# A change to a kernel

A Trainium2 kernel in Tile. Each change is traced through the code before it is run; then its result is given, and at the end why.

## The kernel

This version passes the check below.

~~~python
from contextlib import ExitStack
import concourse.bass as bass
import concourse.tile as tile
from concourse import mybir
from concourse.masks import make_identity
from concourse._compat import with_exitstack
F32 = mybir.dt.float32
I32 = mybir.dt.int32
AF = mybir.ActivationFunctionType
ALU = mybir.AluOpType
AX = mybir.AxisListType
PSUM = bass.MemoryType.PSUM
@with_exitstack
def kernel_body(
    ctx: ExitStack,
    tc: tile.TileContext,
    x: bass.AP,
    codes: bass.AP,
    stream: bass.AP,
    Wq: bass.AP,
    Wk: bass.AP,
    Wv: bass.AP,
    Wp: bass.AP,
    bp: bass.AP,
    cW1: bass.AP,
    cb1: bass.AP,
    cW2: bass.AP,
    cb2: bass.AP,
    mW1: bass.AP,
    mb1: bass.AP,
    mW2: bass.AP,
    mb2: bass.AP,
    W_down: bass.AP,
    b_down: bass.AP,
    W_up: bass.AP,
    b_up: bass.AP,
    ln_w: bass.AP,
    ln_b: bass.AP,
    out: bass.AP,
):
    nc = tc.nc
    B, T, V = x.shape
    HID = cW1.shape[1]
    E, _, BN = W_down.shape
    P = 128
    NT = T // P
    NV = V // P
    NH = HID // P
    HB = NH // 4
    NB = BN // P
    SCALE = float(V) ** -0.5
    EPS = 1e-5
    const = ctx.enter_context(tc.tile_pool(name="const", bufs=1))
    wpool = ctx.enter_context(tc.tile_pool(name="weights", bufs=12))
    apool = ctx.enter_context(tc.tile_pool(name="acts", bufs=10))
    xpool = ctx.enter_context(tc.tile_pool(name="xin", bufs=4))
    rpool = ctx.enter_context(tc.tile_pool(name="rows", bufs=6))
    hpool = ctx.enter_context(tc.tile_pool(name="hid", bufs=3))
    small = ctx.enter_context(tc.tile_pool(name="small", bufs=4))
    ps_acc = ctx.enter_context(tc.tile_pool(name="ps_acc", bufs=4, space=PSUM))
    ps_mm = ctx.enter_context(tc.tile_pool(name="ps_mm", bufs=4, space=PSUM))
    def act(name):
        return apool.tile([P, 4, 512], F32, tag="act", name=name)
    def acc_bank(name):
        return ps_acc.tile([P, 512], F32, tag="acc", name=name)
    def mm_bank(name):
        return ps_mm.tile([P, 512], F32, tag="mm", name=name)
    def weight(eng, src, name):
        w = wpool.tile([P, 4, 512], F32, tag="w", name=name)
        eng.dma_start(out=w, in_=src.rearrange("(c p) n -> p c n", p=P))
        return w
    def load_x(b, what):
        rows = []
        for t in range(NT):
            xn = xpool.tile([P, V], F32, tag="x", name=f"x{what}_{b}_{t}")
            nc.sync.dma_start(out=xn, in_=x[b, t * P : (t + 1) * P, :])
            rows.append(xn)
        return rows
    evacs = [0]
    def evacuate(dst, src):
        evacs[0] += 1
        if evacs[0] % 2:
            nc.vector.tensor_copy(dst, src)
        else:
            nc.scalar.copy(dst, src)
    ident = const.tile([P, P], F32, name="ident")
    make_identity(nc, ident)
    x_rows = load_x(0, "a")
    wq = weight(nc.scalar, Wq, "wq")
    wk = weight(nc.scalar, Wk, "wk")
    wv = weight(nc.scalar, Wv, "wv")
    wp = weight(nc.scalar, Wp, "wp")
    bias_src = (bp, cb1, cb2, mb1, mb2)
    counts = [v.shape[0] // P for v in bias_src]
    nbias = sum(counts)
    bias_rows = const.tile([nbias, P], F32, name="bias_rows")
    at = 0
    for v, n in zip(bias_src, counts):
        nc.scalar.dma_start(
            out=bias_rows[at : at + n, :], in_=v.rearrange("(c p) -> c p", p=P)
        )
        at += n
    bias_ps = mm_bank("bias_ps")
    nc.tensor.transpose(bias_ps[:, :nbias], bias_rows, ident[:nbias, :nbias])
    bias = const.tile([P, nbias], F32, name="bias")
    nc.vector.tensor_copy(bias, bias_ps[:, :nbias])
    starts = [sum(counts[:i]) for i in range(len(counts))]
    bp_c, cb1_c, cb2_c, mb1_c, mb2_c = (
        bias[:, s : s + n] for s, n in zip(starts, counts)
    )
    pos_i = const.tile([P, NV], I32, name="pos_i")
    nc.gpsimd.iota(pos_i, pattern=[[P, NV]], base=0, channel_multiplier=1)
    pos = const.tile([P, NV], F32, name="pos")
    nc.vector.tensor_copy(pos, pos_i)
    code_i = const.tile([P, B], I32, name="code_i")
    nc.scalar.dma_start(out=code_i, in_=codes.partition_broadcast(P))
    code = const.tile([P, B], F32, name="code")
    nc.vector.tensor_copy(code, code_i)
    target = const.tile([P, B, NV], F32, name="target")
    for b in range(B):
        nc.vector.tensor_scalar(target[:, b, :], pos, code[:, b : b + 1], None, ALU.is_equal)
        nc.vector.tensor_add(target[:, b, :], target[:, b, :], cb2_c)
    str_i = const.tile([P, B], I32, name="str_i")
    nc.scalar.dma_start(out=str_i, in_=stream.partition_broadcast(P))
    ex = const.tile([P, B], F32, name="ex")
    nc.vector.tensor_copy(ex, str_i)
    wrap = const.tile([P, B], F32, name="wrap")
    nc.vector.tensor_scalar(wrap, ex, 0.0, float(E), ALU.is_lt, ALU.mult)
    nc.vector.tensor_add(ex, ex, wrap)
    nc.vector.tensor_scalar(ex, ex, 0.0, float(E - 1), ALU.max, ALU.min)
    ex_v = const.tile([P, B], F32, name="ex_v")
    nc.vector.tensor_scalar(ex_v, ex, float(V), None, ALU.mult)
    ex_bn = const.tile([P, B], F32, name="ex_bn")
    nc.vector.tensor_scalar(ex_bn, ex, float(BN), None, ALU.mult)
    idx_e = const.tile([P, B], I32, name="idx_e")
    nc.vector.tensor_copy(idx_e, ex)
    idx_d = const.tile([P, B, NV], I32, name="idx_d")
    idx_u = const.tile([P, B, NB], I32, name="idx_u")
    for b in range(B):
        nc.vector.tensor_scalar(idx_d[:, b, :], pos, ex_v[:, b : b + 1], None, ALU.add)
        nc.vector.tensor_scalar(idx_u[:, b, :], pos[:, :NB], ex_bn[:, b : b + 1], None, ALU.add)
    eps = const.tile([P, 1], F32, name="eps")
    nc.vector.memset(eps, EPS)
    c1, c2 = [], []
    for j in range(HB):
        cols = slice(j * 512, (j + 1) * 512)
        c1.append([weight(nc.gpsimd, cW1[:, cols], f"c1_{j}")])
        c2.append(weight(nc.gpsimd, cW2[cols, :], f"c2_{j}"))
    def project(w, src, dst):
        for d in range(NV):
            ps = acc_bank("proj")
            for c in range(NV):
                nc.tensor.matmul(
                    ps,
                    lhsT=w[:, c, d * P : (d + 1) * P],
                    rhs=src[:, c, :],
                    start=(c == 0),
                    stop=(c == NV - 1),
                )
            evacuate(dst[:, d, :], ps)
    def qkv(b, rows):
        xT = act(f"xT_{b}")
        for d in range(NV):
            ps = mm_bank("xT_ps")
            for t in range(NT):
                nc.tensor.transpose(
                    ps[:, t * P : (t + 1) * P], rows[t][:, d * P : (d + 1) * P], ident
                )
            evacuate(xT[:, d, :], ps)
        q = act(f"q_{b}")
        project(wq, xT, q)
        k = act(f"k_{b}")
        project(wk, xT, k)
        v = act(f"v_{b}")
        for t in range(NT):
            ps = acc_bank("v_ps")
            for c in range(NV):
                nc.tensor.matmul(
                    ps,
                    lhsT=xT[:, c, t * P : (t + 1) * P],
                    rhs=wv[:, c, :],
                    start=(c == 0),
                    stop=(c == NV - 1),
                )
            evacuate(v[:, t, :], ps)
        return q, k, v
    def softmax(b, q, k):
        rows = []
        for t in range(NT):
            ps = mm_bank("scores")
            for c in range(NV):
                nc.tensor.matmul(
                    ps,
                    lhsT=q[:, c, t * P : (t + 1) * P],
                    rhs=k[:, c, :],
                    start=(c == 0),
                    stop=(c == NV - 1),
                )
            top = small.tile([P, 1], F32, name="top")
            nc.vector.tensor_reduce(top, ps, AX.X, ALU.max)
            low = small.tile([P, 1], F32, name="low")
            nc.vector.tensor_scalar(low, top, -SCALE, None, ALU.mult)
            p = rpool.tile([P, T], F32, tag="row", name=f"p_{b}_{t}")
            total = small.tile([P, 1], F32, name="total")
            nc.scalar.activation(p, ps, AF.Exp, bias=low, scale=SCALE, accum_out=total)
            inv = small.tile([P, 1], F32, name="inv")
            nc.vector.reciprocal(inv, total)
            nc.vector.tensor_scalar(p, p, inv, None, ALU.mult)
            rows.append(p)
        return rows
    def attend(b, rows, v):
        pT = act(f"pT_{b}")
        for s in range(NT):
            ps = mm_bank("pT_ps")
            for t in range(NT):
                nc.tensor.transpose(
                    ps[:, t * P : (t + 1) * P], rows[t][:, s * P : (s + 1) * P], ident
                )
            evacuate(pT[:, s, :], ps)
        pre = act(f"pre_{b}")
        project(v, pT, pre)
        attn = act(f"attn_{b}")
        for d in range(NV):
            ps = acc_bank("attn_ps")
            for c in range(NV):
                nc.tensor.matmul(
                    ps,
                    lhsT=wp[:, c, d * P : (d + 1) * P],
                    rhs=pre[:, c, :],
                    start=(c == 0),
                    stop=(c == NV - 1),
                )
            nc.vector.tensor_scalar(attn[:, d, :], ps, bp_c[:, d : d + 1], None, ALU.add)
        return attn
    attn = []
    q, k, v = qkv(0, x_rows)
    for b in range(B):
        if b + 1 < B:
            x_rows = load_x(b + 1, "a")
        p_rows = softmax(b, q, k)
        v_b = v
        if b + 1 < B:
            q, k, v = qkv(b + 1, x_rows)
        attn.append(attend(b, p_rows, v_b))
    def hidden(w1, cb, srcs, b, h, name):
        ps = mm_bank(f"{name}_ps")
        j, r = divmod(h, 4)
        steps = [(w, s, c) for w, s in zip(w1[j], srcs) for c in range(NV)]
        for i, (w, s, c) in enumerate(steps):
            nc.tensor.matmul(
                ps,
                lhsT=w[:, c, r * P : (r + 1) * P],
                rhs=s[:, c, :],
                start=(i == 0),
                stop=(i == len(steps) - 1),
            )
        hT = hpool.tile([P, T], F32, tag="h", name=f"{name}_{b}_{h}")
        nc.scalar.activation(hT, ps, AF.Gelu, bias=cb[:, h : h + 1])
        return hT
    def gather_out(accs, w2, h, hT, stop):
        j, r = divmod(h, 4)
        for d in range(NV):
            nc.tensor.matmul(
                accs[d],
                lhsT=w2[j][:, r, d * P : (d + 1) * P],
                rhs=hT,
                start=(h == 0),
                stop=stop and h == NH - 1,
            )
    cms = []
    steps = [(b, h) for b in range(B) for h in range(NH)]
    ahead = hidden(c1, cb1_c, (attn[0],), 0, 0, "c")
    for i, (b, h) in enumerate(steps):
        hT = ahead
        if i + 1 < len(steps):
            nb, nh = steps[i + 1]
            ahead = hidden(c1, cb1_c, (attn[nb],), nb, nh, "c")
        if h == 0:
            accs = [acc_bank(f"cacc_{d}") for d in range(NV)]
        gather_out(accs, c2, h, hT, True)
        if h == NH - 1:
            cms_b = act(f"cms_{b}")
            for d in range(NV):
                nc.vector.tensor_scalar(
                    cms_b[:, d, :], accs[d], target[:, b, d : d + 1], None, ALU.add
                )
            cms.append(cms_b)
    m1, m2 = [], []
    for j in range(HB):
        cols = slice(j * 512, (j + 1) * 512)
        m1.append(
            [
                weight(nc.gpsimd, mW1[:V, cols], f"m1a_{j}"),
                weight(nc.gpsimd, mW1[V:, cols], f"m1b_{j}"),
            ]
        )
        m2.append(weight(nc.gpsimd, mW2[cols, :], f"m2_{j}"))
    wd_rows = W_down.rearrange("e h k -> (e h) k")
    wu_rows = W_up.rearrange("e k h -> (e k) h")
    bd_rows = b_down.rearrange("e (k o) -> (e k) o", o=1)
    def gathered(dst, rows, idx):
        nc.gpsimd.indirect_dma_start(
            out=dst,
            out_offset=None,
            in_=rows,
            in_offset=bass.IndirectOffsetOnAxis(ap=idx, axis=0),
        )
    def load_adapter(b):
        w = act(f"adw_{b}").rearrange("p c n -> p (c n)")
        wd = w[:, : NV * BN].rearrange("p (c n) -> p c n", c=NV)
        wu = w[:, NV * BN : NV * BN + NB * V].rearrange("p (c n) -> p c n", c=NB)
        bd = small.tile([P, NB], F32, name="bd")
        for c in range(NV):
            gathered(wd[:, c, :], wd_rows, idx_d[:, b, c : c + 1])
        for c in range(NB):
            gathered(wu[:, c, :], wu_rows, idx_u[:, b, c : c + 1])
            gathered(bd[:, c : c + 1], bd_rows, idx_u[:, b, c : c + 1])
        aff = act(f"aff_{b}")
        for i, rows in enumerate((b_up, ln_w, ln_b)):
            gathered(aff[:, i, :], rows, idx_e[:, b : b + 1])
        return wd, wu, bd, aff
    def down(b, y, wd, bd):
        g = act(f"g_{b}")
        for n in range(NB):
            ps = mm_bank("down_ps")
            for c in range(NV):
                nc.tensor.matmul(
                    ps,
                    lhsT=wd[:, c, n * P : (n + 1) * P],
                    rhs=y[:, c, :],
                    start=(c == 0),
                    stop=(c == NV - 1),
                )
            nc.scalar.activation(g[:, n, :], ps, AF.Gelu, bias=bd[:, n : n + 1])
        return g
    def up(b, t, y, g, wu, aff, mv):
        tok = slice(t * P, (t + 1) * P)
        ps = mm_bank("up_ps")
        for n in range(NB):
            nc.tensor.matmul(ps, lhsT=g[:, n, tok], rhs=wu[:, n, :], start=(n == 0), stop=False)
        for c in range(NV):
            nc.tensor.matmul(
                ps[:, c * P : (c + 1) * P],
                lhsT=y[:, c, tok],
                rhs=ident,
                start=False,
                stop=(c == NV - 1),
            )
        h = rpool.tile([P, V], F32, tag="row", name=f"res_{b}_{t}")
        nc.vector.tensor_add(h, ps, aff[:, 0, :])
        stats = small.tile([P, 6], F32, name="stats")
        nc.vector.bn_stats(stats, h)
        nc.vector.bn_aggr(mv[:, t, :], stats)
        return h
    def normalise(b, rows, aff, mv):
        rstd = small.tile([P, NT], F32, name="rstd")
        nc.scalar.activation(rstd, mv[:, :, 1], AF.Sqrt, bias=eps)
        nc.vector.reciprocal(rstd, rstd)
        for t in range(NT):
            h = rows[t]
            nc.vector.tensor_scalar(
                h, h, mv[:, t, 0:1], rstd[:, t : t + 1], ALU.subtract, ALU.mult
            )
            nc.vector.tensor_mul(h, h, aff[:, 1, :])
            nc.vector.tensor_add(h, h, aff[:, 2, :])
            nc.sync.dma_start(out=out[b, t * P : (t + 1) * P, :], in_=h)
    def adapter(b, y, wd, wu, bd, aff):
        g = down(b, y, wd, bd)
        yield
        mv = small.tile([P, NT, 2], F32, name="mv")
        rows = []
        for t in range(NT):
            rows.append(up(b, t, y, g, wu, aff, mv))
            yield
        normalise(b, rows, aff, mv)
    pending = iter(())
    ahead = hidden(m1, mb1_c, (attn[0], cms[0]), 0, 0, "m")
    for i, (b, h) in enumerate(steps):
        hT = ahead
        if i + 1 < len(steps):
            nb, nh = steps[i + 1]
            ahead = hidden(m1, mb1_c, (attn[nb], cms[nb]), nb, nh, "m")
        next(pending, None)
        if h == 0:
            accs = [acc_bank(f"macc_{d}") for d in range(NV)]
            x_rows = load_x(b, "m")
        gather_out(accs, m2, h, hT, False)
        if h == 8:
            ad = load_adapter(b)
        if h == NH - 1:
            y = cms[b]
            for d in range(NV):
                for t in range(NT):
                    nc.tensor.matmul(
                        accs[d][:, t * P : (t + 1) * P],
                        lhsT=x_rows[t][:, d * P : (d + 1) * P],
                        rhs=ident,
                        start=False,
                        stop=(t == NT - 1),
                    )
                nc.vector.scalar_tensor_tensor(
                    y[:, d, :], accs[d], mb2_c[:, d : d + 1], y[:, d, :], ALU.add, ALU.add
                )
                nc.vector.tensor_scalar(y[:, d, :], y[:, d, :], 0.0, 1.0, ALU.max, ALU.min)
            pending = adapter(b, y, *ad)
    for _ in pending:
        pass
_INS = [
    "x",
    "itok_B_17_1546",
    "itok_B_1_2",
    "L0_cond_Wq",
    "L0_cond_Wk",
    "L0_cond_Wv",
    "L0_cond_Wp",
    "L0_cond_bp",
    "L0_cond_cW1",
    "L0_cond_cb1",
    "L0_cond_cW2",
    "L0_cond_cb2",
    "L0_cond_mW1",
    "L0_cond_mb1",
    "L0_cond_mW2",
    "L0_cond_mb2",
    "L1_cond_W_down",
    "L1_cond_b_down",
    "L1_cond_W_up",
    "L1_cond_b_up",
    "L1_cond_ln_w",
    "L1_cond_ln_b",
]
def kernel(**inputs):
    import numpy as np
    import concourse.bacc as bacc
    from concourse.bass_utils import run_bass_kernel_spmd
    nc = bacc.Bacc("TRN2", target_bir_lowering=False, num_devices=1)
    arrays, args = {}, []
    for name in _INS:
        a = np.ascontiguousarray(inputs[name])
        arrays[f"in_{name}"] = a
        args.append(
            nc.dram_tensor(
                f"in_{name}", a.shape, mybir.dt.from_np(a.dtype), kind="ExternalInput"
            ).ap()
        )
    out = nc.dram_tensor("out_0", tuple(inputs["x"].shape), F32, kind="ExternalOutput").ap()
    with tile.TileContext(nc) as tc:
        kernel_body(tc, *args, out)
    r = run_bass_kernel_spmd(nc, [arrays], core_ids=[0])
    return r.results[0]["out_0"]
~~~

## The check

Each version is built for the chip and then run in the instruction-level simulator with its race detector on. The run must end, and the outputs must be finite and agree with the reference within bounds. A version can fail by a data race, a semaphore race, a deadlock, NaN or inf, wrong values, a read of memory that it has not written, or a refusal by the build. The simulator fills memory that was never written with NaN and refuses most reads of bytes that still belong to an earlier tile. Tile gives a tile its slot at its first write; tiles of one tag take their slots in the order in which the code first writes them, while other ready work may be reordered; a deadlock over slots is found when the kernel is built.

## Change 1, to the kernel above

~~~diff
--- before.py
+++ after.py
@@ -53,8 +53,8 @@
     const = ctx.enter_context(tc.tile_pool(name="const", bufs=1))
     wpool = ctx.enter_context(tc.tile_pool(name="weights", bufs=12))
     apool = ctx.enter_context(tc.tile_pool(name="acts", bufs=10))
-    xpool = ctx.enter_context(tc.tile_pool(name="xin", bufs=4))
-    rpool = ctx.enter_context(tc.tile_pool(name="rows", bufs=6))
+    xpool = ctx.enter_context(tc.tile_pool(name="xin", bufs=6))
+    rpool = ctx.enter_context(tc.tile_pool(name="rows", bufs=5))
     hpool = ctx.enter_context(tc.tile_pool(name="hid", bufs=3))
     small = ctx.enter_context(tc.tile_pool(name="small", bufs=4))
     ps_acc = ctx.enter_context(tc.tile_pool(name="ps_acc", bufs=4, space=PSUM))
@@ -85,18 +85,44 @@
             nc.scalar.copy(dst, src)
     ident = const.tile([P, P], F32, name="ident")
     make_identity(nc, ident)
+    wq = weight(nc.sync, Wq, "wq")
+    wk = weight(nc.scalar, Wk, "wk")
     x_rows = load_x(0, "a")
-    wq = weight(nc.scalar, Wq, "wq")
-    wk = weight(nc.scalar, Wk, "wk")
     wv = weight(nc.scalar, Wv, "wv")
-    wp = weight(nc.scalar, Wp, "wp")
+    wp = weight(nc.sync, Wp, "wp")
+    def transposed(w, name):
+        wT = act(name)
+        for d in range(NV):
+            ps = mm_bank("wT_ps")
+            for c in range(NV):
+                nc.tensor.transpose(
+                    ps[:, c * P : (c + 1) * P], w[:, c, d * P : (d + 1) * P], ident
+                )
+            evacuate(wT[:, d, :], ps)
+        return wT
+    def product(aT, b, name):
+        out = wpool.tile([P, 4, 512], F32, tag="w", name=name)
+        for i in range(NV):
+            ps = acc_bank("prod_ps")
+            for c in range(NV):
+                nc.tensor.matmul(
+                    ps,
+                    lhsT=aT[:, c, i * P : (i + 1) * P],
+                    rhs=b[:, c, :],
+                    start=(c == 0),
+                    stop=(c == NV - 1),
+                )
+            evacuate(out[:, i, :], ps)
+        return out
+    w_qk = product(transposed(wq, "wqT"), transposed(wk, "wkT"), "w_qk")
+    w_vp = product(transposed(wv, "wvT"), wp, "w_vp")
     bias_src = (bp, cb1, cb2, mb1, mb2)
     counts = [v.shape[0] // P for v in bias_src]
     nbias = sum(counts)
     bias_rows = const.tile([nbias, P], F32, name="bias_rows")
     at = 0
     for v, n in zip(bias_src, counts):
-        nc.scalar.dma_start(
+        nc.gpsimd.dma_start(
             out=bias_rows[at : at + n, :], in_=v.rearrange("(c p) -> c p", p=P)
         )
         at += n
@@ -113,7 +139,7 @@
     pos = const.tile([P, NV], F32, name="pos")
     nc.vector.tensor_copy(pos, pos_i)
     code_i = const.tile([P, B], I32, name="code_i")
-    nc.scalar.dma_start(out=code_i, in_=codes.partition_broadcast(P))
+    nc.gpsimd.dma_start(out=code_i, in_=codes.partition_broadcast(P))
     code = const.tile([P, B], F32, name="code")
     nc.vector.tensor_copy(code, code_i)
     target = const.tile([P, B, NV], F32, name="target")
@@ -121,7 +147,7 @@
         nc.vector.tensor_scalar(target[:, b, :], pos, code[:, b : b + 1], None, ALU.is_equal)
         nc.vector.tensor_add(target[:, b, :], target[:, b, :], cb2_c)
     str_i = const.tile([P, B], I32, name="str_i")
-    nc.scalar.dma_start(out=str_i, in_=stream.partition_broadcast(P))
+    nc.gpsimd.dma_start(out=str_i, in_=stream.partition_broadcast(P))
     ex = const.tile([P, B], F32, name="ex")
     nc.vector.tensor_copy(ex, str_i)
     wrap = const.tile([P, B], F32, name="wrap")
@@ -158,7 +184,7 @@
                     stop=(c == NV - 1),
                 )
             evacuate(dst[:, d, :], ps)
-    def qkv(b, rows):
+    def transposed_x(b, rows):
         xT = act(f"xT_{b}")
         for d in range(NV):
             ps = mm_bank("xT_ps")
@@ -167,23 +193,11 @@
                     ps[:, t * P : (t + 1) * P], rows[t][:, d * P : (d + 1) * P], ident
                 )
             evacuate(xT[:, d, :], ps)
-        q = act(f"q_{b}")
-        project(wq, xT, q)
-        k = act(f"k_{b}")
-        project(wk, xT, k)
-        v = act(f"v_{b}")
-        for t in range(NT):
-            ps = acc_bank("v_ps")
-            for c in range(NV):
-                nc.tensor.matmul(
-                    ps,
-                    lhsT=xT[:, c, t * P : (t + 1) * P],
-                    rhs=wv[:, c, :],
-                    start=(c == 0),
-                    stop=(c == NV - 1),
-                )
-            evacuate(v[:, t, :], ps)
-        return q, k, v
+        return xT
+    def queries(b, xT):
+        u = act(f"u_{b}")
+        project(w_qk, xT, u)
+        return u
     def softmax(b, q, k):
         rows = []
         for t in range(NT):
@@ -208,7 +222,7 @@
             nc.vector.tensor_scalar(p, p, inv, None, ALU.mult)
             rows.append(p)
         return rows
-    def attend(b, rows, v):
+    def attend(b, rows, x_rows):
         pT = act(f"pT_{b}")
         for s in range(NT):
             ps = mm_bank("pT_ps")
@@ -217,31 +231,43 @@
                     ps[:, t * P : (t + 1) * P], rows[t][:, s * P : (s + 1) * P], ident
                 )
             evacuate(pT[:, s, :], ps)
-        pre = act(f"pre_{b}")
-        project(v, pT, pre)
+        mix = act(f"mix_{b}")
+        for d in range(NV):
+            ps = acc_bank("mix_ps")
+            for s in range(NT):
+                nc.tensor.matmul(
+                    ps,
+                    lhsT=x_rows[s][:, d * P : (d + 1) * P],
+                    rhs=pT[:, s, :],
+                    start=(s == 0),
+                    stop=(s == NT - 1),
+                )
+            evacuate(mix[:, d, :], ps)
         attn = act(f"attn_{b}")
         for d in range(NV):
             ps = acc_bank("attn_ps")
             for c in range(NV):
                 nc.tensor.matmul(
                     ps,
-                    lhsT=wp[:, c, d * P : (d + 1) * P],
-                    rhs=pre[:, c, :],
+                    lhsT=w_vp[:, c, d * P : (d + 1) * P],
+                    rhs=mix[:, c, :],
                     start=(c == 0),
                     stop=(c == NV - 1),
                 )
             nc.vector.tensor_scalar(attn[:, d, :], ps, bp_c[:, d : d + 1], None, ALU.add)
         return attn
     attn = []
-    q, k, v = qkv(0, x_rows)
+    xT = transposed_x(0, x_rows)
+    u = queries(0, xT)
     for b in range(B):
+        rows_b = x_rows
         if b + 1 < B:
             x_rows = load_x(b + 1, "a")
-        p_rows = softmax(b, q, k)
-        v_b = v
+        p_rows = softmax(b, u, xT)
         if b + 1 < B:
-            q, k, v = qkv(b + 1, x_rows)
-        attn.append(attend(b, p_rows, v_b))
+            xT = transposed_x(b + 1, x_rows)
+            u = queries(b + 1, xT)
+        attn.append(attend(b, p_rows, rows_b))
     def hidden(w1, cb, srcs, b, h, name):
         ps = mm_bank(f"{name}_ps")
         j, r = divmod(h, 4)
~~~

### Trace

1. The diff, hunk by hunk.
 - Pools: tag "x" goes from 4 to 6 slots and tag "row" from 6 to 5.
 - Loads: `wq` and `wp` move to the sync queue, and `wq` and `wk` now precede `load_x(0, "a")`. `transposed` uses tags "act" and "mm". `product` uses "acc" and "w". They create `wqT`, `wkT`, `w_qk`, `wvT` and `w_vp`.
 - Three small loads (`bias_rows`, `code_i`, `str_i`) move to gpsimd.
 - `qkv` becomes `transposed_x` plus `queries`, so the tiles q, k and v become u.
 - `attend` takes `x_rows`. `mix` replaces `pre`, and `w_vp` replaces `wp`.
 - The driver loop keeps `rows_b = x_rows` across the next load.

2. Sizes. `act` is [P, 4, 512] and holds `evacuate(xT[:, d, :], ps)` for d below NV, with NT·128 columns written to a 512-wide bank, so V = T = 512 and NV = NT = 4. The weight pool of 12 fits HID = 2048: four projections plus c1 and c2 at HB = 4 make 12, and m1 and m2 also make 12. B is not printed. The act pool of 10 fits B = 4 (attn and cms take 2B, the adapter 2). The guards `if b + 1 < B` and the per-row codes imply B of at least 2.

3. Is the algebra kept? `transposed` puts W[cP+j, dP+p] at `wT[p, d, cP+j]`, which is W transposed. `product` sums `aT[:, c, i].T @ b[:, c, :]`, giving Wq·Wkᵀ and Wv·Wp. `project(w_qk, xT, u)` gives (x·Wq·Wkᵀ)ᵀ, and `softmax(b, u, xT)` contracts it with xᵀ, which equals q·kᵀ. In `attend`, `lhsT=x_rows[s][:, d * P : (d + 1) * P]` against `pT[:, s, :]` gives (p·x)ᵀ, and `w_vp` then gives (p·x·Wv·Wp)ᵀ. The values are the same up to fp32 rounding. The inner name `out` in `product` is local and does not touch the kernel's `out`.

4. Are the new operands legal? The fp32 transposes write 128-column slices of an fp32 bank. The matmuls write 512 fp32 columns, one 2 KiB bank, which the Trainium skill gives as the limit for one matmul. Each of these product and mix groups has its own acc bank with `start=(c == 0)` or `start=(s == 0)`. Evacuation is by VectorE or ScalarE. No operand is refused here.

5. Does tag "w" block? The order of first writes is wq, wk, wv, wp (the DMAs), then w_qk, w_vp, then c1_0, c2_0 up to c2_3: 14 tiles in 12 slots. Tiles 13 and 14 take the slots of wq and wk, last read by the transposes that feed `w_qk`. Those transposes depend on nothing later, so this closes. The m weights take the slots of wv, wp, w_qk, w_vp and the c tiles, all last read before the m phase's own reads. No cycle.

6. Does the pool growth fit? Per partition, the large pools are 12·8192 + 10·8192 + 6·2048 + 5·2048 + 3·2048 = 208,896 bytes. `small` has eight tags of 4 slots at 32 bytes: 1,024. In `const`, with B = 4 and BN = 256: ident 512, bias_rows 512, bias (44 columns) 192, the pos pair 64, the code pair 64, target 64, six small rows 192, idx_d 64, idx_u 32, eps 32, giving 1,728. The sum is 211,648, against about 208 KiB usable as the Trainium skill's SBUF page puts it. It fits by about 1.2 KiB under the inferred B and BN. Whether `make_identity` takes space of its own is not printed.

7. Tag "row" with 5 slots: four `p` tiles live from `softmax(b)` to `attend(b)`, and the next softmax follows that attend in code. Its first p takes slot 5 and its second waits for a `p` of b, which only the pT transposes hold. In the adapter four `res` tiles live until `normalise`. This closes.

8. Tag "x" with 6 slots. Before, x rows died at the transposes in `qkv`, so four slots sufficed. Now `attend(b, p_rows, rows_b)` reads them in `mix`. Trip b = 0: x_0 rows 0 to 3 hold slots 0 to 3. `load_x(1, "a")` writes rows 0 and 1 into slots 4 and 5. Row 2 needs a seventh slot, so its DMA must wait until x_0 row 0 is released, that is until the last `mix_0` matmul that reads it. Row 3 waits for x_0 row 1 in the same way.

9. Can `mix_0` run before those rows arrive? In code, `transposed_x(1)` and `queries(1)` stand before `attend(0)`. PE work that is ready may be reordered, so code order on the PE alone does not settle it. The slots do. Tag "act" is first written in code order: wqT, wkT, wvT, xT_0, u_0, xT_1, u_1, pT_0, mix_0. So pT_0 cannot be first written before xT_1 and u_1 have been.

10. What does xT_1's first write need? It is `evacuate(xT[:, 0, :], ps)`, which reads the whole bank after the loop `for t in range(NT)` has transposed all four rows of x_1, rows 2 and 3 included. u_1's first write needs all of xT_1 as well. Therefore pT_0 waits for x_1 rows 2 and 3.

11. The circle: x_1 row 2's DMA waits for x_0 row 0's release; that release waits for `mix_0`; `mix_0` reads `pT[:, s, :]`; pT_0 comes after xT_1; xT_1 needs x_1 row 2. Free act slots do not break it, because the order within the tag holds even with slots to spare.

12. A second circle on tag "mm": the four `xT_ps` banks of b = 1 precede `pT_ps` and can be started with rows 0 and 1. They take all 4 slots and cannot be evacuated without rows 2 and 3. The first `pT_ps` is a fifth tile and waits on them. Each circle alone suffices.

13. Could the x slots free themselves earlier? The readers of x_0 row 0 are the xT_0 transposes and the `mix_0` matmuls with s = 0 for d = 0 to 3. The latter all need pT_0. Two batches held together want 8 slots, and 6 are given.

14. The remaining places: the moved small loads on gpsimd precede the c weight loads and wait on nothing late. They write the same tiles under the same names before `tensor_copy` or the transpose reads them. No fault there.

15. Weighing: the algebra, operands and weight slots hold, and the space sum fits narrowly. The slot circle at b = 0 is met on every schedule once B is at least 2, and the build itself would find it. The forecast is a deadlock over tag "x" against tags "act" and "mm".

Verdict before the run: it deadlocks (chance of passing: 4 in 100).

### Result

The version deadlocked.

~~~text
DeadlockException: Deadlock detected!
Tile xa_1_2_351 (needed by I-352, InstDMACopy from kernel.py::76) is waiting for a slot of tag 'x' of pool 'xin' (bufs=6); all of that tag's slots are held by xa_0_0_91, xa_0_1_93, xa_0_2_95, xa_0_3_97, xa_1_0_347, xa_1_1_349.
Tile m2_0_1805 (needed by I-1806, InstDMACopy from kernel.py::70) is waiting for a slot of tag 'w' of pool 'weights' (bufs=12); all of that tag's slots are held by c1_0_281, c1_1_285, c1_2_289, c1_3_293, c2_0_283, c2_1_287, c2_2_291, c2_3_295, m1a_0_1801, m1b_0_1803, w_qk_153, w_vp_203.
Tile pT_ps_466 (needed by I-467, InstMatmult from kernel.py::230) is waiting for a slot of tag 'mm' of pool 'ps_mm' (bufs=4); all of that tag's slots are held by xT_ps_416, xT_ps_422, xT_ps_428, xT_ps_434.
If the tiles on a line above must be live at the same time, raise bufs= for their tag or give some of them another tag.
  line 473, in kernel: with tile.TileContext(nc) as tc:
~~~

## Trying a fix

Steps 8 to 13 found this: `xa_1_2` waits with bufs=6 while `xa_0_0` to `xa_0_3`, `xa_1_0` and `xa_1_1` hold tag 'x', and four `xT_ps` tiles block `pT_ps` on tag 'mm'. Two batches need 8 slots; tags "row" and "h" can pay with 4 and 2.

~~~diff
--- before.py
+++ after.py
@@ -54,7 +54,7 @@
     wpool = ctx.enter_context(tc.tile_pool(name="weights", bufs=12))
     apool = ctx.enter_context(tc.tile_pool(name="acts", bufs=10))
-    xpool = ctx.enter_context(tc.tile_pool(name="xin", bufs=6))
-    rpool = ctx.enter_context(tc.tile_pool(name="rows", bufs=5))
-    hpool = ctx.enter_context(tc.tile_pool(name="hid", bufs=3))
+    xpool = ctx.enter_context(tc.tile_pool(name="xin", bufs=8))
+    rpool = ctx.enter_context(tc.tile_pool(name="rows", bufs=4))
+    hpool = ctx.enter_context(tc.tile_pool(name="hid", bufs=2))
     small = ctx.enter_context(tc.tile_pool(name="small", bufs=4))
     ps_acc = ctx.enter_context(tc.tile_pool(name="ps_acc", bufs=4, space=PSUM))
~~~

Eight slots let all of x_1 load beside x_0, so `xT_ps` drains before `mix_0`. Four rows suffice because each group of p or res tiles ends, in code, before the next begins; two h tiles cover `ahead` and `hT`. The three pools still total 14 slots of 2048 bytes, leaving the narrow sum of 211,648 unchanged. That unproved space total is the main risk, since the deadlock may have hidden a refusal; otherwise a pass is expected. Chance of passing: 88 in 100.

The patched version passed the check.

The run confirms that 8 slots for tag 'x' build and pass beside 4 for tag "row" and 2 for tag "h"; each count was not tested alone, and the patched version was not run on a chip. The patch cures the fault and keeps the whole rewrite of the projections. It gives up one "row" slot and one "h" slot, so a next softmax row or hidden tile may have less room to start early.

## Why change 1 failed

The deciding rule, that tiles of one tag are first written in code order and take their slots then, comes from the stated check; the slots held come from the message.

In the kernel before change 1, `qkv` turned the rows into `xT`, and `attend` read `v` and not the token rows. Those rows therefore died at the transposes, and four slots were enough.

On a chip. The build stops while the instructions are being ordered, so no program exists and nothing reaches a chip.

The trace in hindsight. The forecast was right. Step 8 decided it, with "Row 2 needs a seventh slot", and step 12 found the 'mm' circle that the message prints. Both hold. Step 2's "the adapter 2" counts only what `load_adapter` takes, `adw_b` and `aff_b`; `down` adds `g_b`, making three in all, while 10 still stands as the peak for B = 4, since in code `g_b` follows the last read of `attn[b]`.

B and BN in steps 2 and 6 were inferred. The result shows `c1_0` to `c1_3` and `xa_0_0` to `xa_0_3`, so HB = 4 and NT = 4. The patched version keeps the 14 slots of 2,048 bytes and changes no other pool, so its pass settles the space doubt. Step 12's "Each circle alone suffices" is reasoned, not run.

The 'w' line of the message is likely a consequence: `w_qk` and `w_vp` are held for work behind the circle, and the patched version passed with that tag untouched.

To carry over. When a change makes a later stage read loaded tiles directly while the next batch's load and transposes precede that stage in code, count both batches' tiles against `bufs` of their tag, and check whether the release needs a slot of any tag, here 'act' or 'mm', that the next batch's tiles must take first.
